# A change to a kernel

A Trainium2 kernel in raw Bass. Each change is traced through the code before it is run; then its result is given, and at the end why.

## The inputs

The reference program's inputs, by name, type and shape:

~~~text
x: float32 [64, 64, 256]
cond_512: float32 [64, 128]
L0_cond_down_project: float32 [256, 64]
L0_cond_down_gamma: float32 [128, 64]
L0_cond_down_beta: float32 [128, 64]
L0_cond_up_project: float32 [64, 256]
L0_cond_up_gamma: float32 [128, 256]
L0_cond_up_beta: float32 [128, 256]
L1_cond_weight: float32 [256, 256]
L1_cond_bias: float32 [256]
L1_cond_affine_w: float32 [256, 128]
L1_cond_affine_b: float32 [256]
~~~

## The kernel

This version passes the check below.

~~~python
from collections import namedtuple
from contextlib import ExitStack
import concourse.bass as bass
from concourse import mybir
ALU = mybir.AluOpType
ACT = mybir.ActivationFunctionType
F32 = mybir.dt.float32
F32R = mybir.dt.float32r
P = 128
Tile = namedtuple("Tile", "n parity half")
CLAMP = 256.0
EPS = 1e-8
def bass_cond_resid(nc, x, cond, down_project, down_gamma, down_beta, up_project, up_gamma, up_beta,
                    weight, bias, affine_w, affine_b, out):
    B, S, D = x.shape
    H = down_project.shape[1]
    C = cond.shape[1]
    DC = D // P
    T = 512
    TB = T // S
    TILES = B * S // T
    TJ = T // P
    HT = T // 2
    HB = TB // 2
    GAIN = float(C) ** -0.5
    WARM = 8
    assert H == P // 2 and C == P and DC == 2 and TILES >= 8 and TILES % 2 == 0
    x_tiles = x.rearrange("b s d -> (b s) d").rearrange("(t j p) d -> t p j d", p=P, j=TJ)
    out_tiles = out.rearrange("b s d -> (b s) d").rearrange("(t j p) d -> t p j d", p=P, j=TJ)
    with ExitStack() as ctx:
        def sb(name, shape, dt=F32):
            return ctx.enter_context(nc.sbuf_tensor(name, shape, dt))
        def psum(name, shape):
            return ctx.enter_context(nc.psum_tensor(name, shape, F32))
        def sem(name):
            return ctx.enter_context(nc.semaphore(name))
        ident = sb("ident", [P, P])
        ones = sb("ones", [P, H])
        ones_r = sb("ones_r", [P, P], F32R)
        cond_sb = sb("cond_sb", [B, C])
        condT = sb("condT", [C, B])
        dp_sb = sb("dp_sb", [P, DC, H])
        dgb_sb = sb("dgb_sb", [C, 2, H])
        up_sb = sb("up_sb", [P, D])
        up_hi = sb("up_hi", [P, D], F32R)
        up_lo = sb("up_lo", [P, D], F32R)
        ugb_sb = sb("ugb_sb", [C, 2, D])
        w_sb = sb("w_sb", [P, DC, D])
        wT = sb("wT", [P, DC, D])
        wT_sq = sb("wT_sq", [P, DC, D])
        aff_sb = sb("aff_sb", [P, DC, C])
        affT = sb("affT", [C, D])
        vec_rows = sb("vec_rows", [2 * DC, P])
        vec_cols = sb("vec_cols", [P, 2 * DC])
        down_tab = sb("down_tab", [P, 2, TILES, HB])
        up_tab = sb("up_tab", [P, 2, DC, B])
        style = sb("style", [P, DC, B])
        style_sq = sb("style_sq", [P, DC, B])
        demod = sb("demod", [P, DC, B])
        dm_q = sb("dm_q", [P, DC, B])
        dm_r = sb("dm_r", [P, DC, B])
        dm_t = sb("dm_t", [P, DC, B])
        x_nat = sb("x_nat", [P, 2, TJ, D])
        xT = sb("xT", [P, 2, DC, T])
        sum_sc = sb("sum_sc", [P, HT])
        act_hl = sb("act_hl", [P, 2, T], F32R)
        act_sum = sb("act_sum", [P, T])
        off_sc = sb("off_sc", [P, DC, T])
        x2 = sb("x2", [P, TILES, DC, T])
        xm = sb("xm", [P, 2, DC, T])
        z = sb("z", [P, 2, DC, T])
        out_nat = sb("out_nat", [P, TILES, TJ, D])
        ps_io = psum("ps_io", [P, 2 * T])
        ps_down = psum("ps_down", [P, 2, HT])
        pre = ps_down[:, 0]
        ps_sum = psum("ps_sum", [P, T])
        ps_up = psum("ps_up", [P, DC, T])
        ps_y = psum("ps_y", [P, DC, T])
        x_loaded = [sem(f"x_loaded{i}") for i in range(2)]
        out_stored = sem("out_stored")
        cond_in, dp_in, dgb_in, up_in = sem("cond_in"), sem("dp_in"), sem("dgb_in"), sem("up_in")
        ugb_in, w_in, aff_in, vec_in = sem("ugb_in"), sem("w_in"), sem("aff_in"), sem("vec_in")
        zeroed, ident_ready, ones_ready = sem("zeroed"), sem("ident_ready"), sem("ones_ready")
        condT_ps, condT_sb = sem("condT_ps"), sem("condT_sb")
        dtab_ps, dtab_sb = sem("dtab_ps"), sem("dtab_sb")
        utab_ps, utab_sb = sem("utab_ps"), sem("utab_sb")
        affT_ps, affT_sb = sem("affT_ps"), sem("affT_sb")
        wT_ps, wT_sb, wsq_ready = sem("wT_ps"), sem("wT_sb"), sem("wsq_ready")
        style_ps, style_sb, ssq_ready = sem("style_ps"), sem("style_sb"), sem("ssq_ready")
        norm_ps, norm_ready, root_done, newton = sem("norm_ps"), sem("norm_ready"), sem("root_done"), sem("newton")
        up_hi_ready, up_lo_ready = sem("up_hi_ready"), sem("up_lo_ready")
        xT_ps, xT_sb, x_doubled = sem("xT_ps"), sem("xT_sb"), sem("x_doubled")
        down_ps, down_scaled, pre_ready = sem("down_ps"), sem("down_scaled"), sem("pre_ready")
        hi_ready, lo_ready = sem("hi_ready"), sem("lo_ready")
        up_ps, up_scaled, up_added, act_sum_ready = sem("up_ps"), sem("up_scaled"), sem("up_added"), sem("act_sum_ready")
        off_scaled, x2_ready, xm_ready = sem("off_scaled"), sem("x2_ready"), sem("xm_ready")
        end_off_scaled, end_x2_ready, end_xm_ready = sem("end_off_scaled"), sem("end_x2_ready"), sem("end_xm_ready")
        y_ps = [sem(f"y_ps{c}") for c in range(DC)]
        y_scaled = [sem(f"y_scaled{c}") for c in range(DC)]
        y_capped = [sem(f"y_capped{c}") for c in range(DC)]
        z_ready = [sem(f"z_ready{c}") for c in range(DC)]
        z_ps, out_ready = sem("z_ps"), sem("out_ready")
        FIRST = 3
        PAIRS = (TILES - 1 - FIRST) // 2
        def steps(eng, step):
            def peeled(k):
                def tile(lag):
                    n = k - lag
                    return Tile(n, n % 2, n // 2) if 0 <= n < TILES else None
                step(tile, k)
            for k in range(FIRST):
                peeled(k)
            with eng.Fori(0, PAIRS) as pair:
                for u in range(2):
                    def tile(lag):
                        k = FIRST + u - lag
                        return Tile(2 * pair + k, k % 2, pair + k // 2)
                    step(tile, None)
            for k in range(FIRST + 2 * PAIRS, TILES + 3):
                peeled(k)
        def wait(eng, s, count):
            if not isinstance(count, int) or count > 0:
                eng.wait_ge(s, count)
        def at_end(t):
            return isinstance(t.n, int) and t.n == TILES - 1
        def per_batch(table):
            return table.unsqueeze(3).to_broadcast([P, table.shape[1], table.shape[2], S])
        def by_batch(tile):
            return tile.rearrange("p c (b s) -> p c b s", s=S)
        block = ctx.enter_context(nc.Block())
        @block.sync
        def _(sp):
            def load(n, parity):
                wait(sp, xT_ps, n - 1)
                sp.dma_start(x_nat[:, parity], x_tiles[n]).then_inc(x_loaded[parity], 16)
            load(0, 0)
            sp.dma_start(cond_sb[:], cond).then_inc(cond_in, 16)
            sp.dma_start(dp_sb[:], down_project.rearrange("(c p) h -> p c h", p=P)).then_inc(dp_in, 16)
            sp.dma_start(dgb_sb[:, 0], down_gamma).then_inc(dgb_in, 16)
            sp.dma_start(dgb_sb[:, 1], down_beta).then_inc(dgb_in, 16)
            load(1, 1)
            with sp.Fori(1, TILES // 2) as pair:
                for parity in range(2):
                    load(2 * pair + parity, parity)
            with sp.Fori(0, TILES) as n:
                sp.wait_ge(out_ready, n + 2)
                sp.dma_start(out_tiles[n], out_nat[:, n]).then_inc(out_stored, 16)
            sp.wait_ge(out_stored, 16 * TILES)
        @block.scalar
        def _(act):
            act.wait_ge(condT_ps, 1)
            act.activation(condT[:], ps_sum[:, 0:B], ACT.Copy).then_inc(condT_sb, 1)
            act.sem_inc(out_ready, 1)
            def evacuate_xT(t):
                act.wait_ge(xT_ps, t.n + 1)
                wait(act, down_ps, t.n - 1)
                act.activation(xT[:, t.parity].rearrange("p c t -> p (c t)"), ps_io[:], ACT.Copy).then_inc(xT_sb, 1)
            def double(t):
                act.activation(x2[:, t.n].rearrange("p c t -> p (c t)"), ps_io[:], ACT.Copy,
                               scale=2.0).then_inc(x_doubled, 1)
            def relu_high(t):
                act.wait_ge(pre_ready, t.n + 1)
                wait(act, up_ps, t.n - 1)
                act.activation(act_hl[0:H, t.parity, 0:HT], pre[0:H], ACT.Relu)
                act.activation(act_hl[H:P, t.parity, HT:T], pre[H:P], ACT.Relu).then_inc(hi_ready, 1)
            def evacuate_sum(t):
                act.wait_ge(up_ps, t.n + 1)
                wait(act, off_scaled, t.n)
                act.activation(act_sum[:], ps_sum[:], ACT.Copy).then_inc(act_sum_ready, 1)
            def evacuate_out(t):
                act.wait_ge(z_ps, t.n + 1)
                act.activation(out_nat[:, t.n].rearrange("p j d -> p (j d)"), ps_io[:], ACT.Copy).then_inc(out_ready, 1)
            def styles():
                act.wait_ge(affT_sb, 1)
                act.wait_ge(style_ps, 1)
                for c in range(DC):
                    last = act.activation(style[:, c], ps_sum[:, c * B:(c + 1) * B], ACT.Identity,
                                          bias=vec_cols[:, c:c + 1], scale=GAIN)
                last.then_inc(style_sb, 1)
            def evacuate_weight():
                act.wait_ge(wT_ps, 1)
                act.activation(wT[:].rearrange("p c o -> p (c o)"), ps_y[:, 0], ACT.Copy).then_inc(wT_sb, 1)
            def root():
                act.wait_ge(norm_ready, 1)
                act.activation(dm_t[:], dm_q[:], ACT.Sqrt).then_inc(root_done, 1)
            def demodulate(t, c):
                act.wait_ge(y_ps[c], t.n + 1)
                for b in range(TB):
                    tokens = ps_y[:, c, b * S:(b + 1) * S]
                    last = act.activation(tokens, tokens, ACT.Identity, bias=vec_cols[:, DC + c:DC + c + 1],
                                          scale=demod[:, c, bass.ds(t.n * TB + b, 1)])
                last.then_inc(y_scaled[c], 1)
            def step(tile, first):
                if first in (1, 2):
                    evacuate_sum(tile(1))
                if tile(-1):
                    evacuate_xT(tile(-1))
                if tile(1) and first not in (1, 2):
                    evacuate_sum(tile(1))
                if tile(0):
                    relu_high(tile(0))
                if first == 0:
                    styles()
                    evacuate_weight()
                if first == 1:
                    root()
                if tile(-1):
                    double(tile(-1))
                if first == 2:
                    act.wait_ge(newton, 5)
                if tile(2):
                    demodulate(tile(2), 0)
                if tile(3):
                    evacuate_out(tile(3))
            evacuate_xT(Tile(0, 0, 0))
            act.wait_ge(affT_ps, 1)
            act.activation(affT[:], ps_up[:, 1, 0:D], ACT.Copy)
            act.activation(vec_cols[:], ps_up[:, 1, D:D + 2 * DC], ACT.Copy).then_inc(affT_sb, 1)
            double(Tile(0, 0, 0))
            act.wait_ge(up_in, 32)
            act.activation(up_hi[:], up_sb[:], ACT.Copy).then_inc(up_hi_ready, 1)
            steps(act, step)
        @block.vector
        def _(dve):
            dve.memset(ones[:], 1.0)
            dve.memset(ones_r[:].bitcast(F32), 1.0).then_inc(ones_ready, 1)
            dve.wait_ge(dtab_ps, 1)
            for g in range(2):
                for half in range(2):
                    rows = slice(half * H, (half + 1) * H)
                    src = ps_y[rows, 1, g * B:(g + 1) * B].rearrange("p (t b) -> p t b", b=TB)
                    last = dve.tensor_copy(down_tab[rows, g], src[:, :, half * HB:(half + 1) * HB])
            last.then_inc(dtab_sb, 1)
            def tables():
                dve.wait_ge(utab_ps, 1)
                dve.tensor_copy(up_tab[:].rearrange("p g c b -> p (g c b)"), ps_up[:, 0, 0:2 * DC * B]).then_inc(utab_sb, 1)
                dve.wait_ge(utab_sb, 1)
            def add_eps():
                dve.wait_ge(norm_ps, 1)
                dve.tensor_scalar(dm_q[:].rearrange("p c b -> p (c b)"), ps_y[:, 1, 0:DC * B], EPS, None,
                                  ALU.add).then_inc(norm_ready, 1)
            def demodulation():
                dve.wait_ge(root_done, 1)
                dve.reciprocal(dm_r[:], dm_t[:]).then_inc(newton, 1)
                dve.wait_ge(newton, 1)
                dve.tensor_tensor(dm_t[:], dm_r[:], dm_r[:], ALU.mult).then_inc(newton, 1)
                dve.wait_ge(newton, 2)
                dve.tensor_tensor(dm_q[:], dm_t[:], dm_q[:], ALU.mult).then_inc(newton, 1)
                dve.wait_ge(newton, 3)
                dve.tensor_scalar(dm_t[:], dm_q[:], -0.5, 1.5, ALU.mult, ALU.add).then_inc(newton, 1)
                dve.wait_ge(newton, 4)
                dve.tensor_tensor(demod[:], dm_t[:], dm_r[:], ALU.mult).then_inc(newton, 1)
                dve.wait_ge(newton, 5)
            def scale_down(t):
                dve.wait_ge(down_ps, t.n + 1)
                wait(dve, pre_ready, t.n)
                for g, scaled in ((1, sum_sc[:]), (0, pre)):
                    tab = down_tab[:, g, t.n, :].unsqueeze(2).to_broadcast([P, HB, S])
                    last = dve.tensor_tensor(scaled.rearrange("p (b s) -> p b s", s=S),
                                             ps_down[:, g].rearrange("p (b s) -> p b s", s=S), tab, ALU.mult)
                last.then_inc(down_scaled, 1)
            def sum_down(t):
                dve.wait_ge(down_scaled, t.n + 1)
                dve.tensor_tensor(pre, pre, sum_sc[:], ALU.add).then_inc(pre_ready, 1)
            def relu_low(t):
                dve.wait_ge(hi_ready, t.n + 1)
                dve.scalar_tensor_tensor(out=act_hl[H:P, t.parity, 0:HT], in0=pre[0:H], scalar=0.0,
                                         in1=act_hl[0:H, t.parity, 0:HT].bitcast(F32), op0=ALU.max, op1=ALU.subtract)
                dve.scalar_tensor_tensor(out=act_hl[0:H, t.parity, HT:T], in0=pre[H:P], scalar=0.0,
                                         in1=act_hl[H:P, t.parity, HT:T].bitcast(F32), op0=ALU.max,
                                         op1=ALU.subtract).then_inc(lo_ready, 1)
            def scale_up(t):
                dve.wait_ge(up_ps, t.n + 1)
                dve.tensor_tensor(by_batch(ps_up[:]), by_batch(ps_up[:]), per_batch(up_tab[:, 0, :, bass.ds(t.n * TB, TB)]),
                                  ALU.mult).then_inc(up_scaled, 1)
            def add_up(t):
                dve.wait_ge(up_scaled, t.n + 1)
                dve.wait_ge(x_doubled, t.n + 1)
                dve.tensor_tensor(x2[:, t.n], ps_up[:], x2[:, t.n], ALU.add).then_inc(up_added, 1)
            def offset_share(t):
                dve.wait_ge(act_sum_ready, t.n + 1)
                dve.tensor_tensor(ps_sum[:].rearrange("p (b s) -> p b s", s=S),
                                  ps_sum[:].rearrange("p (b s) -> p b s", s=S),
                                  up_tab[:, 1, 1, t.n * TB:(t.n + 1) * TB].unsqueeze(2).to_broadcast([P, TB, S]),
                                  ALU.mult).then_inc(end_off_scaled, 1)
            def modulate_share(t):
                dve.wait_ge(end_off_scaled, 1)
                dve.wait_ge(up_added, t.n + 1)
                dve.tensor_tensor(x2[:, t.n, 1], ps_sum[:], x2[:, t.n, 1], ALU.add).then_inc(end_x2_ready, 1)
                dve.wait_ge(end_x2_ready, 1)
                wait(dve, y_ps[DC - 1], t.n - 1)
                dve.tensor_tensor(xm[:, t.parity, 1].rearrange("p (b s) -> p b s", s=S),
                                  x2[:, t.n, 1].rearrange("p (b s) -> p b s", s=S),
                                  style[:, 1, t.n * TB:(t.n + 1) * TB].unsqueeze(2).to_broadcast([P, TB, S]),
                                  ALU.mult).then_inc(end_xm_ready, 1)
            def demodulate(t, c):
                dve.wait_ge(y_ps[c], t.n + 1)
                tab = demod[:, c, bass.ds(t.n * TB, TB)].unsqueeze(2).to_broadcast([P, TB, S])
                tokens = ps_y[:, c].rearrange("p (b s) -> p b s", s=S)
                dve.tensor_tensor(tokens, tokens, tab, ALU.mult).then_inc(y_scaled[c], 1)
            def cap(t, c):
                dve.wait_ge(y_scaled[c], t.n + 1)
                shift = vec_cols[:, DC + c:DC + c + 1] if c == 1 else 0.0
                dve.tensor_scalar(ps_y[:, c], ps_y[:, c], shift, CLAMP, ALU.add, ALU.min).then_inc(y_capped[c], 1)
            def finish(t, c):
                dve.wait_ge(y_capped[c], t.n + 1)
                dve.scalar_tensor_tensor(out=z[:, t.parity, c], in0=ps_y[:, c], scalar=-CLAMP, in1=x2[:, t.n, c],
                                         op0=ALU.max, op1=ALU.add).then_inc(z_ready[c], 1)
            def step(tile, first):
                if first == 0:
                    dve.wait_ge(dtab_sb, 1)
                if first in (1, 2):
                    scale_up(tile(1))
                    add_up(tile(1))
                if tile(0):
                    scale_down(tile(0))
                if tile(3):
                    cap(tile(3), 1)
                if tile(0):
                    sum_down(tile(0))
                if tile(3):
                    finish(tile(3), 1)
                if first == 0:
                    tables()
                if first == 1:
                    add_eps()
                if first in (0, 1):
                    relu_low(tile(0))
                if tile(1) and first not in (1, 2):
                    scale_up(tile(1))
                    if at_end(tile(1)):
                        offset_share(tile(1))
                    add_up(tile(1))
                    if at_end(tile(1)):
                        modulate_share(tile(1))
                if first == 1:
                    demodulation()
                if tile(0) and first not in (0, 1):
                    relu_low(tile(0))
                if tile(2):
                    demodulate(tile(2), 1)
                    cap(tile(2), 0)
                    finish(tile(2), 0)
            steps(dve, step)
        @block.gpsimd
        def _(pool):
            pool.memset(ident[:], 0.0).then_inc(zeroed, 1)
            pool.wait_ge(zeroed, 1)
            pool.affine_select(out=ident[:], in_=ident[:], compare_op=ALU.not_equal, fill=1.0, base=0,
                               pattern=[[-1, P]], channel_multiplier=1).then_inc(ident_ready, 1)
            pool.dma_start(aff_sb[:], affine_w.rearrange("(c p) w -> p c w", p=P)).then_inc(aff_in, 16)
            pool.dma_start(vec_rows[0:DC], affine_b.rearrange("(c p) -> c p", p=P)).then_inc(vec_in, 16)
            pool.dma_start(vec_rows[DC:2 * DC], bias.rearrange("(c p) -> c p", p=P)).then_inc(vec_in, 16)
            pool.dma_start(up_sb[0:H, :], up_project).then_inc(up_in, 16)
            pool.dma_start(up_sb[H:P, :], up_project).then_inc(up_in, 16)
            pool.dma_start(ugb_sb[:, 0], up_gamma).then_inc(ugb_in, 16)
            pool.dma_start(ugb_sb[:, 1], up_beta).then_inc(ugb_in, 16)
            pool.dma_start(w_sb[:], weight.rearrange("(o p) c -> p o c", p=P)).then_inc(w_in, 16)
            def share(t):
                return 1 if at_end(t) else DC
            def weights():
                pool.wait_ge(up_hi_ready, 1)
                pool.tensor_tensor(up_lo[:], up_sb[:], up_hi[:].bitcast(F32), ALU.subtract).then_inc(up_lo_ready, 1)
                pool.wait_ge(style_sb, 1)
                pool.tensor_tensor(style_sq[:], style[:], style[:], ALU.mult).then_inc(ssq_ready, 1)
                pool.wait_ge(wT_sb, 1)
                pool.tensor_tensor(wT_sq[:], wT[:], wT[:], ALU.mult).then_inc(wsq_ready, 1)
                pool.wait_ge(utab_sb, 1)
            def offset(t):
                pool.wait_ge(act_sum_ready, t.n + 1)
                wait(pool, x2_ready, t.n)
                chunks = share(t)
                sums = by_batch(act_sum[:].unsqueeze(1).to_broadcast([P, chunks, T]))
                pool.tensor_tensor(by_batch(off_sc[:, 0:chunks]), sums,
                                   per_batch(up_tab[:, 1, 0:chunks, bass.ds(t.n * TB, TB)]),
                                   ALU.mult).then_inc(off_scaled, 1)
                pool.wait_ge(off_scaled, t.n + 1)
                pool.wait_ge(up_added, t.n + 1)
                pool.tensor_tensor(x2[:, t.n, 0:chunks], x2[:, t.n, 0:chunks], off_sc[:, 0:chunks],
                                   ALU.add).then_inc(x2_ready, 1)
            def modulate(t):
                pool.wait_ge(x2_ready, t.n + 1)
                wait(pool, y_ps[DC - 1], t.n - 1)
                chunks = share(t)
                pool.tensor_tensor(by_batch(xm[:, t.parity, 0:chunks]), by_batch(x2[:, t.n, 0:chunks]),
                                   per_batch(style[:, 0:chunks, bass.ds(t.n * TB, TB)]), ALU.mult).then_inc(xm_ready, 1)
            def step(tile, first):
                if first == 0:
                    weights()
                if tile(1):
                    offset(tile(1))
                    modulate(tile(1))
            steps(pool, step)
        @block.tensor
        def _(pe):
            def transpose_in(t):
                pe.wait_ge(x_loaded[t.parity], 16 * (t.half + 1))
                wait(pe, x_doubled, t.n)
                wait(pe, out_ready, t.n - 3)
                for c in range(DC):
                    for j in range(TJ):
                        last = pe.transpose(ps_io[:, c * T + j * P:c * T + (j + 1) * P],
                                            x_nat[:, t.parity, j, c * P:(c + 1) * P], ident[:])
                last.then_inc(xT_ps, 1)
            def down(t):
                pe.wait_ge(xT_sb, t.n + 1)
                wait(pe, hi_ready, t.n)
                wait(pe, lo_ready, t.n)
                for g in range(2):
                    for c in range(DC):
                        for half in range(2):
                            last = pe.matmul(ps_down[half * H:(half + 1) * H, g],
                                             dp_sb[:, c] if g == 0 else ones[:],
                                             xT[:, t.parity, c, half * HT:(half + 1) * HT],
                                             start=(c == 0), stop=(c == DC - 1))
                last.then_inc(down_ps, 1)
            def up(t):
                pe.wait_ge(hi_ready, t.n + 1)
                pe.wait_ge(lo_ready, t.n + 1)
                wait(pe, up_added, t.n)
                wait(pe, act_sum_ready, t.n)
                for c in range(DC):
                    pe.matmul(ps_up[:, c], up_hi[:, c * P:(c + 1) * P], act_hl[:, t.parity], start=True, stop=False)
                    pe.matmul(ps_up[:, c], up_lo[:, c * P:(c + 1) * P], act_hl[:, t.parity], start=False, stop=True)
                pe.matmul(ps_sum[:], ones_r[:], act_hl[:, t.parity], start=True, stop=True).then_inc(up_ps, 1)
            def linear(t, o):
                pe.wait_ge(xm_ready, t.n + 1)
                if at_end(t):
                    pe.wait_ge(end_xm_ready, 1)
                wait(pe, z_ready[o], t.n)
                for c in range(DC):
                    last = pe.matmul(ps_y[:, o], wT[:, c, o * P:(o + 1) * P], xm[:, t.parity, c],
                                     start=(c == 0), stop=(c == DC - 1))
                last.then_inc(y_ps[o], 1)
            def transpose_out(t):
                pe.wait_ge(x_doubled, min(t.n + 5, TILES) if isinstance(t.n, int) else t.n + 5)
                pe.wait_ge(out_ready, t.n + 1)
                for c in range(DC):
                    pe.wait_ge(z_ready[c], t.n + 1)
                    for j in range(TJ):
                        last = pe.transpose(ps_io[:, j * D + c * P:j * D + (c + 1) * P],
                                            z[:, t.parity, c, j * P:(j + 1) * P], ident[:])
                last.then_inc(z_ps, 1)
            def keep_busy(count):
                for _ in range(count):
                    pe.matmul(ps_y[:, 0, 0:P], ident[:], ident[:], start=True, stop=True)
            pe.wait_ge(ident_ready, 1)
            keep_busy(WARM)
            pe.wait_ge(cond_in, 16)
            pe.transpose(ps_sum[:, 0:B], cond_sb[:], ident[0:B, 0:B]).then_inc(condT_ps, 1)
            transpose_in(Tile(0, 0, 0))
            pe.wait_ge(condT_sb, 1)
            pe.wait_ge(dgb_in, 32)
            for g in range(2):
                for half in range(2):
                    last = pe.matmul(ps_y[half * H:(half + 1) * H, 1, g * B:(g + 1) * B], dgb_sb[:, g], condT[:],
                                     start=True, stop=True)
            last.then_inc(dtab_ps, 1)
            pe.wait_ge(aff_in, 16)
            pe.wait_ge(vec_in, 32)
            for c in range(DC):
                pe.transpose(ps_up[:, 1, c * P:(c + 1) * P], aff_sb[:, c], ident[:])
            pe.transpose(ps_up[:, 1, D:D + 2 * DC], vec_rows[:], ident[0:2 * DC, 0:2 * DC]).then_inc(affT_ps, 1)
            def tables():
                pe.wait_ge(ugb_in, 32)
                for g in range(2):
                    for c in range(DC):
                        last = pe.matmul(ps_up[:, 0, (g * DC + c) * B:(g * DC + c + 1) * B],
                                         ugb_sb[:, g, c * P:(c + 1) * P], condT[:], start=True, stop=True)
                last.then_inc(utab_ps, 1)
                pe.wait_ge(affT_sb, 1)
                for c in range(DC):
                    last = pe.matmul(ps_sum[:, c * B:(c + 1) * B], affT[:, c * P:(c + 1) * P], condT[:],
                                     start=True, stop=True)
                last.then_inc(style_ps, 1)
            def transpose_weight():
                pe.wait_ge(w_in, 16)
                for c in range(DC):
                    for o in range(DC):
                        last = pe.transpose(ps_y[:, 0, c * D + o * P:c * D + (o + 1) * P],
                                            w_sb[:, o, c * P:(c + 1) * P], ident[:])
                last.then_inc(wT_ps, 1)
            def norms():
                pe.wait_ge(wsq_ready, 1)
                pe.wait_ge(ssq_ready, 1)
                pe.wait_ge(dtab_sb, 1)
                for o in range(DC):
                    for c in range(DC):
                        last = pe.matmul(ps_y[:, 1, o * B:(o + 1) * B], wT_sq[:, c, o * P:(o + 1) * P],
                                         style_sq[:, c], start=(c == 0), stop=(c == DC - 1))
                last.then_inc(norm_ps, 1)
            def step(tile, first):
                if first == 0:
                    pe.wait_ge(dp_in, 16)
                    pe.wait_ge(ones_ready, 1)
                if first == 1:
                    pe.wait_ge(up_lo_ready, 1)
                    pe.wait_ge(utab_sb, 1)
                    pe.wait_ge(style_sb, 1)
                if first in (1, 2):
                    up(tile(1))
                if tile(0):
                    down(tile(0))
                if tile(-1):
                    transpose_in(tile(-1))
                if first == 0:
                    tables()
                    transpose_weight()
                if first == 1:
                    norms()
                    keep_busy(6)
                if tile(1) and first not in (1, 2):
                    up(tile(1))
                if first == 2:
                    pe.wait_ge(wT_sb, 1)
                    pe.wait_ge(norm_ready, 1)
                if tile(2):
                    for o in range(DC):
                        linear(tile(2), o)
                if tile(3):
                    transpose_out(tile(3))
            steps(pe, step)
_INS = ['x', 'cond_512', 'L0_cond_down_project', 'L0_cond_down_gamma', 'L0_cond_down_beta', 'L0_cond_up_project',
        'L0_cond_up_gamma', 'L0_cond_up_beta', 'L1_cond_weight', 'L1_cond_bias', 'L1_cond_affine_w',
        'L1_cond_affine_b']
_OUTS = [((64, 64, 256), 'float32')]
def kernel(**inputs):
    import numpy as _np
    import concourse.bacc as _bacc
    from concourse import mybir as _mybir
    from concourse.bass_utils import run_bass_kernel_spmd as _run
    nc = _bacc.Bacc("TRN2", target_bir_lowering=False, num_devices=1)
    arrays, args = {}, []
    for name in _INS:
        a = _np.ascontiguousarray(inputs[name])
        arrays[f"in_{name}_dram"] = a
        args.append(nc.dram_tensor(f"in_{name}_dram", a.shape, _mybir.dt.from_np(a.dtype), kind="ExternalInput").ap())
    for i, (shape, dtype) in enumerate(_OUTS):
        dt = _mybir.dt.from_np(_np.dtype(dtype))
        args.append(nc.dram_tensor(f"out_{i}_dram", shape, dt, kind="ExternalOutput").ap())
    bass_cond_resid(nc, *args)
    r = _run(nc, [arrays], core_ids=[0])
    return r.results[0]["out_0_dram"]
~~~

## The check

Each version is built for the chip and then run in the instruction-level simulator with its race detector on. The run must end, and the outputs must be finite and agree with the reference within bounds. A version can fail by a data race, a semaphore race, a deadlock, NaN or inf, wrong values, a read of memory that it has not written, or a refusal by the build. The simulator fills memory that was never written with NaN and refuses most reads of bytes that still belong to an earlier tile. The race detector takes semaphore waits and drains, with what follows from them, as order. Queue order serves between TensorE's matmuls and transposes, except in the row-tile case below; on another engine it does not order a compute instruction's write after an earlier compute instruction's read, whatever the distance. It also counts as data races, when nothing orders them, two engines on one PSUM bank and 32-partition quadrant, reads included; two matmuls from different row tiles of one tiling mode into one bank and quadrant; and two Pool instructions in which different Q7 cores both read or both write the same 16 partitions, the cores being counted from each operand's start partition. A wait on an engine's compute instruction covers its earlier compute instructions. Most reads of SBUF or PSUM bytes last written under another tensor's name are refused, padding included.

## Change 1, to the kernel above

~~~diff
--- before.py
+++ after.py
@@ -102,31 +102,36 @@
         z_ps, out_ready = sem("z_ps"), sem("out_ready")
         FIRST = 3
         PAIRS = (TILES - 1 - FIRST) // 2
-        def steps(eng, step):
-            def peeled(k):
-                def tile(lag):
-                    n = k - lag
-                    return Tile(n, n % 2, n // 2) if 0 <= n < TILES else None
-                step(tile, k)
-            for k in range(FIRST):
-                peeled(k)
+        LAST = TILES - 1
+        assert FIRST + 2 * PAIRS == LAST
+        def at(n):
+            return Tile(n, n % 2, n // 2)
+        def steady(eng, step):
             with eng.Fori(0, PAIRS) as pair:
                 for u in range(2):
                     def tile(lag):
                         k = FIRST + u - lag
                         return Tile(2 * pair + k, k % 2, pair + k // 2)
-                    step(tile, None)
-            for k in range(FIRST + 2 * PAIRS, TILES + 3):
-                peeled(k)
+                    step(tile)
         def wait(eng, s, count):
             if not isinstance(count, int) or count > 0:
                 eng.wait_ge(s, count)
-        def at_end(t):
-            return isinstance(t.n, int) and t.n == TILES - 1
+        def shared(t):
+            return isinstance(t.n, int) and t.n >= TILES - 2
+        def shares(t):
+            return t.n - (TILES - 3)
         def per_batch(table):
             return table.unsqueeze(3).to_broadcast([P, table.shape[1], table.shape[2], S])
         def by_batch(tile):
             return tile.rearrange("p c (b s) -> p c b s", s=S)
+        def chunk_by_batch(chunk):
+            return chunk.rearrange("p (b s) -> p b s", s=S)
+        def chunk_per_batch(table):
+            return table.unsqueeze(2).to_broadcast([P, table.shape[1], S])
+        def y_bank(t, c):
+            if isinstance(t.n, int) and t.n == LAST:
+                return ps_down[:].rearrange("p g t -> p (g t)") if c == 0 else ps_sum[:]
+            return ps_y[:, c]
         block = ctx.enter_context(nc.Block())
         @block.sync
         def _(sp):
@@ -142,10 +147,14 @@
             with sp.Fori(1, TILES // 2) as pair:
                 for parity in range(2):
                     load(2 * pair + parity, parity)
-            with sp.Fori(0, TILES) as n:
+            with sp.Fori(0, LAST) as n:
                 sp.wait_ge(out_ready, n + 2)
                 sp.dma_start(out_tiles[n], out_nat[:, n]).then_inc(out_stored, 16)
-            sp.wait_ge(out_stored, 16 * TILES)
+            for part in range(2):
+                sp.wait_ge(out_ready, TILES + 1 + part)
+                blocks = slice(part * TJ // 2, (part + 1) * TJ // 2)
+                sp.dma_start(out_tiles[LAST][:, blocks], out_nat[:, LAST, blocks]).then_inc(out_stored, 16)
+            sp.wait_ge(out_stored, 16 * (TILES + 1))
         @block.scalar
         def _(act):
             act.wait_ge(condT_ps, 1)
@@ -170,6 +179,10 @@
             def evacuate_out(t):
                 act.wait_ge(z_ps, t.n + 1)
                 act.activation(out_nat[:, t.n].rearrange("p j d -> p (j d)"), ps_io[:], ACT.Copy).then_inc(out_ready, 1)
+            def evacuate_last(part):
+                act.wait_ge(z_ps, TILES + part)
+                act.activation(out_nat[:, LAST, part * TJ // 2:(part + 1) * TJ // 2].rearrange("p j d -> p (j d)"),
+                               ps_io[:, part * T:(part + 1) * T], ACT.Copy).then_inc(out_ready, 1)
             def styles():
                 act.wait_ge(affT_sb, 1)
                 act.wait_ge(style_ps, 1)
@@ -190,36 +203,48 @@
                     last = act.activation(tokens, tokens, ACT.Identity, bias=vec_cols[:, DC + c:DC + c + 1],
                                           scale=demod[:, c, bass.ds(t.n * TB + b, 1)])
                 last.then_inc(y_scaled[c], 1)
-            def step(tile, first):
-                if first in (1, 2):
-                    evacuate_sum(tile(1))
-                if tile(-1):
-                    evacuate_xT(tile(-1))
-                if tile(1) and first not in (1, 2):
-                    evacuate_sum(tile(1))
-                if tile(0):
-                    relu_high(tile(0))
-                if first == 0:
-                    styles()
-                    evacuate_weight()
-                if first == 1:
-                    root()
-                if tile(-1):
-                    double(tile(-1))
-                if first == 2:
-                    act.wait_ge(newton, 5)
-                if tile(2):
-                    demodulate(tile(2), 0)
-                if tile(3):
-                    evacuate_out(tile(3))
-            evacuate_xT(Tile(0, 0, 0))
+            evacuate_xT(at(0))
             act.wait_ge(affT_ps, 1)
             act.activation(affT[:], ps_up[:, 1, 0:D], ACT.Copy)
             act.activation(vec_cols[:], ps_up[:, 1, D:D + 2 * DC], ACT.Copy).then_inc(affT_sb, 1)
-            double(Tile(0, 0, 0))
+            double(at(0))
             act.wait_ge(up_in, 32)
             act.activation(up_hi[:], up_sb[:], ACT.Copy).then_inc(up_hi_ready, 1)
-            steps(act, step)
+            evacuate_xT(at(1))
+            relu_high(at(0))
+            styles()
+            evacuate_weight()
+            double(at(1))
+            evacuate_sum(at(0))
+            evacuate_xT(at(2))
+            relu_high(at(1))
+            root()
+            double(at(2))
+            evacuate_sum(at(1))
+            evacuate_xT(at(3))
+            relu_high(at(2))
+            double(at(3))
+            act.wait_ge(newton, 5)
+            demodulate(at(0), 0)
+            def step(tile):
+                evacuate_xT(tile(-1))
+                evacuate_sum(tile(1))
+                relu_high(tile(0))
+                double(tile(-1))
+                demodulate(tile(2), 0)
+                evacuate_out(tile(3))
+            steady(act, step)
+            evacuate_sum(at(LAST - 1))
+            relu_high(at(LAST))
+            demodulate(at(LAST - 2), 0)
+            evacuate_sum(at(LAST))
+            evacuate_out(at(LAST - 3))
+            demodulate(at(LAST - 1), 0)
+            demodulate(at(LAST - 1), 1)
+            evacuate_out(at(LAST - 2))
+            evacuate_out(at(LAST - 1))
+            for part in range(2):
+                evacuate_last(part)
         @block.vector
         def _(dve):
             dve.memset(ones[:], 1.0)
@@ -279,69 +304,112 @@
                 dve.tensor_tensor(x2[:, t.n], ps_up[:], x2[:, t.n], ALU.add).then_inc(up_added, 1)
             def offset_share(t):
                 dve.wait_ge(act_sum_ready, t.n + 1)
-                dve.tensor_tensor(ps_sum[:].rearrange("p (b s) -> p b s", s=S),
-                                  ps_sum[:].rearrange("p (b s) -> p b s", s=S),
-                                  up_tab[:, 1, 1, t.n * TB:(t.n + 1) * TB].unsqueeze(2).to_broadcast([P, TB, S]),
+                dve.tensor_tensor(chunk_by_batch(ps_sum[:]), chunk_by_batch(ps_sum[:]),
+                                  chunk_per_batch(up_tab[:, 1, 1, t.n * TB:(t.n + 1) * TB]),
                                   ALU.mult).then_inc(end_off_scaled, 1)
-            def modulate_share(t):
-                dve.wait_ge(end_off_scaled, 1)
+            def add_share(t):
+                dve.wait_ge(end_off_scaled, shares(t))
                 dve.wait_ge(up_added, t.n + 1)
                 dve.tensor_tensor(x2[:, t.n, 1], ps_sum[:], x2[:, t.n, 1], ALU.add).then_inc(end_x2_ready, 1)
-                dve.wait_ge(end_x2_ready, 1)
+            def modulate_share(t):
+                dve.wait_ge(end_x2_ready, shares(t))
                 wait(dve, y_ps[DC - 1], t.n - 1)
-                dve.tensor_tensor(xm[:, t.parity, 1].rearrange("p (b s) -> p b s", s=S),
-                                  x2[:, t.n, 1].rearrange("p (b s) -> p b s", s=S),
-                                  style[:, 1, t.n * TB:(t.n + 1) * TB].unsqueeze(2).to_broadcast([P, TB, S]),
+                dve.tensor_tensor(chunk_by_batch(xm[:, t.parity, 1]), chunk_by_batch(x2[:, t.n, 1]),
+                                  chunk_per_batch(style[:, 1, t.n * TB:(t.n + 1) * TB]),
                                   ALU.mult).then_inc(end_xm_ready, 1)
             def demodulate(t, c):
                 dve.wait_ge(y_ps[c], t.n + 1)
-                tab = demod[:, c, bass.ds(t.n * TB, TB)].unsqueeze(2).to_broadcast([P, TB, S])
-                tokens = ps_y[:, c].rearrange("p (b s) -> p b s", s=S)
-                dve.tensor_tensor(tokens, tokens, tab, ALU.mult).then_inc(y_scaled[c], 1)
-            def cap(t, c):
+                tokens = chunk_by_batch(y_bank(t, c))
+                dve.tensor_tensor(tokens, tokens, chunk_per_batch(demod[:, c, bass.ds(t.n * TB, TB)]),
+                                  ALU.mult).then_inc(y_scaled[c], 1)
+            def cap(t, c, biased):
                 dve.wait_ge(y_scaled[c], t.n + 1)
-                shift = vec_cols[:, DC + c:DC + c + 1] if c == 1 else 0.0
-                dve.tensor_scalar(ps_y[:, c], ps_y[:, c], shift, CLAMP, ALU.add, ALU.min).then_inc(y_capped[c], 1)
+                dve.tensor_scalar(y_bank(t, c), y_bank(t, c), 0.0 if biased else vec_cols[:, DC + c:DC + c + 1], CLAMP,
+                                  ALU.add, ALU.min).then_inc(y_capped[c], 1)
             def finish(t, c):
                 dve.wait_ge(y_capped[c], t.n + 1)
-                dve.scalar_tensor_tensor(out=z[:, t.parity, c], in0=ps_y[:, c], scalar=-CLAMP, in1=x2[:, t.n, c],
+                dve.scalar_tensor_tensor(out=z[:, t.parity, c], in0=y_bank(t, c), scalar=-CLAMP, in1=x2[:, t.n, c],
                                          op0=ALU.max, op1=ALU.add).then_inc(z_ready[c], 1)
-            def step(tile, first):
-                if first == 0:
-                    dve.wait_ge(dtab_sb, 1)
-                if first in (1, 2):
-                    scale_up(tile(1))
-                    add_up(tile(1))
-                if tile(0):
-                    scale_down(tile(0))
-                if tile(3):
-                    cap(tile(3), 1)
-                if tile(0):
-                    sum_down(tile(0))
-                if tile(3):
-                    finish(tile(3), 1)
-                if first == 0:
-                    tables()
-                if first == 1:
-                    add_eps()
-                if first in (0, 1):
-                    relu_low(tile(0))
-                if tile(1) and first not in (1, 2):
-                    scale_up(tile(1))
-                    if at_end(tile(1)):
-                        offset_share(tile(1))
-                    add_up(tile(1))
-                    if at_end(tile(1)):
-                        modulate_share(tile(1))
-                if first == 1:
-                    demodulation()
-                if tile(0) and first not in (0, 1):
-                    relu_low(tile(0))
-                if tile(2):
-                    demodulate(tile(2), 1)
-                    cap(tile(2), 0)
-                    finish(tile(2), 0)
-            steps(dve, step)
+            def last_chunk():
+                c = DC - 1
+                dve.wait_ge(y_ps[c], TILES)
+                halves = [slice(part * HT, (part + 1) * HT) for part in range(2)]
+                for part in range(2):
+                    tokens = chunk_by_batch(y_bank(at(LAST), c)[:, halves[part]])
+                    first = LAST * TB + part * HB
+                    dve.tensor_tensor(tokens, tokens, chunk_per_batch(demod[:, c, first:first + HB]),
+                                      ALU.mult).then_inc(y_scaled[c], 1)
+                for part in range(2):
+                    tokens = y_bank(at(LAST), c)[:, halves[part]]
+                    dve.wait_ge(y_scaled[c], TILES + part)
+                    dve.tensor_scalar(tokens, tokens, vec_cols[:, DC + c:DC + c + 1], CLAMP, ALU.add,
+                                      ALU.min).then_inc(y_capped[c], 1)
+                for part in range(2):
+                    dve.wait_ge(y_capped[c], TILES + part)
+                    dve.scalar_tensor_tensor(out=z[:, LAST % 2, c, halves[part]],
+                                             in0=y_bank(at(LAST), c)[:, halves[part]], scalar=-CLAMP,
+                                             in1=x2[:, LAST, c, halves[part]], op0=ALU.max,
+                                             op1=ALU.add).then_inc(z_ready[c], 1)
+            dve.wait_ge(dtab_sb, 1)
+            scale_down(at(0))
+            sum_down(at(0))
+            tables()
+            relu_low(at(0))
+            scale_up(at(0))
+            add_up(at(0))
+            scale_down(at(1))
+            sum_down(at(1))
+            add_eps()
+            relu_low(at(1))
+            demodulation()
+            scale_up(at(1))
+            add_up(at(1))
+            scale_down(at(2))
+            sum_down(at(2))
+            relu_low(at(2))
+            demodulate(at(0), 1)
+            cap(at(0), 0, biased=True)
+            cap(at(0), 1, biased=False)
+            finish(at(0), 0)
+            def step(tile):
+                scale_down(tile(0))
+                finish(tile(3), 1)
+                sum_down(tile(0))
+                scale_up(tile(1))
+                add_up(tile(1))
+                relu_low(tile(0))
+                demodulate(tile(2), 1)
+                cap(tile(2), 0, biased=True)
+                cap(tile(2), 1, biased=False)
+                finish(tile(2), 0)
+            steady(dve, step)
+            scale_down(at(LAST))
+            finish(at(LAST - 3), 1)
+            sum_down(at(LAST))
+            scale_up(at(LAST - 1))
+            offset_share(at(LAST - 1))
+            add_up(at(LAST - 1))
+            relu_low(at(LAST))
+            add_share(at(LAST - 1))
+            cap(at(LAST - 2), 0, biased=True)
+            modulate_share(at(LAST - 1))
+            finish(at(LAST - 2), 0)
+            demodulate(at(LAST - 2), 1)
+            cap(at(LAST - 2), 1, biased=False)
+            finish(at(LAST - 2), 1)
+            scale_up(at(LAST))
+            offset_share(at(LAST))
+            add_up(at(LAST))
+            add_share(at(LAST))
+            modulate_share(at(LAST))
+            cap(at(LAST - 1), 0, biased=True)
+            cap(at(LAST - 1), 1, biased=True)
+            finish(at(LAST - 1), 0)
+            finish(at(LAST - 1), 1)
+            demodulate(at(LAST), 0)
+            cap(at(LAST), 0, biased=False)
+            finish(at(LAST), 0)
+            last_chunk()
         @block.gpsimd
         def _(pool):
             pool.memset(ident[:], 0.0).then_inc(zeroed, 1)
@@ -357,7 +425,7 @@
             pool.dma_start(ugb_sb[:, 1], up_beta).then_inc(ugb_in, 16)
             pool.dma_start(w_sb[:], weight.rearrange("(o p) c -> p o c", p=P)).then_inc(w_in, 16)
             def share(t):
-                return 1 if at_end(t) else DC
+                return 1 if shared(t) else DC
             def weights():
                 pool.wait_ge(up_hi_ready, 1)
                 pool.tensor_tensor(up_lo[:], up_sb[:], up_hi[:].bitcast(F32), ALU.subtract).then_inc(up_lo_ready, 1)
@@ -384,13 +452,17 @@
                 chunks = share(t)
                 pool.tensor_tensor(by_batch(xm[:, t.parity, 0:chunks]), by_batch(x2[:, t.n, 0:chunks]),
                                    per_batch(style[:, 0:chunks, bass.ds(t.n * TB, TB)]), ALU.mult).then_inc(xm_ready, 1)
-            def step(tile, first):
-                if first == 0:
-                    weights()
-                if tile(1):
-                    offset(tile(1))
-                    modulate(tile(1))
-            steps(pool, step)
+            weights()
+            for n in range(FIRST - 1):
+                offset(at(n))
+                modulate(at(n))
+            def step(tile):
+                offset(tile(1))
+                modulate(tile(1))
+            steady(pool, step)
+            for n in range(LAST - 1, TILES):
+                offset(at(n))
+                modulate(at(n))
         @block.tensor
         def _(pe):
             def transpose_in(t):
@@ -422,15 +494,21 @@
                 for c in range(DC):
                     pe.matmul(ps_up[:, c], up_hi[:, c * P:(c + 1) * P], act_hl[:, t.parity], start=True, stop=False)
                     pe.matmul(ps_up[:, c], up_lo[:, c * P:(c + 1) * P], act_hl[:, t.parity], start=False, stop=True)
+                if shared(t) and shares(t) > 1:
+                    pe.wait_ge(end_x2_ready, shares(t) - 1)
                 pe.matmul(ps_sum[:], ones_r[:], act_hl[:, t.parity], start=True, stop=True).then_inc(up_ps, 1)
             def linear(t, o):
-                pe.wait_ge(xm_ready, t.n + 1)
-                if at_end(t):
-                    pe.wait_ge(end_xm_ready, 1)
-                wait(pe, z_ready[o], t.n)
-                for c in range(DC):
-                    last = pe.matmul(ps_y[:, o], wT[:, c, o * P:(o + 1) * P], xm[:, t.parity, c],
-                                     start=(c == 0), stop=(c == DC - 1))
+                if not isinstance(t.n, int) or t.n < LAST:
+                    wait(pe, z_ready[o], t.n)
+                elif o == 1:
+                    pe.wait_ge(end_x2_ready, shares(t))
+                for i, c in enumerate(reversed(range(DC)) if shared(t) else range(DC)):
+                    if c == 0:
+                        pe.wait_ge(xm_ready, t.n + 1)
+                    elif shared(t):
+                        pe.wait_ge(end_xm_ready, shares(t))
+                    last = pe.matmul(y_bank(t, o), wT[:, c, o * P:(o + 1) * P], xm[:, t.parity, c],
+                                     start=(i == 0), stop=(i == DC - 1))
                 last.then_inc(y_ps[o], 1)
             def transpose_out(t):
                 pe.wait_ge(x_doubled, min(t.n + 5, TILES) if isinstance(t.n, int) else t.n + 5)
@@ -441,14 +519,24 @@
                         last = pe.transpose(ps_io[:, j * D + c * P:j * D + (c + 1) * P],
                                             z[:, t.parity, c, j * P:(j + 1) * P], ident[:])
                 last.then_inc(z_ps, 1)
-            def keep_busy(count):
+            def transpose_last():
+                pe.wait_ge(out_ready, LAST + 1)
+                pe.wait_ge(z_ready[0], TILES)
+                for part in range(2):
+                    pe.wait_ge(z_ready[1], TILES + part)
+                    for c in range(DC):
+                        for j in range(part * TJ // 2, (part + 1) * TJ // 2):
+                            last = pe.transpose(ps_io[:, j * D + c * P:j * D + (c + 1) * P],
+                                                z[:, LAST % 2, c, j * P:(j + 1) * P], ident[:])
+                    last.then_inc(z_ps, 1)
+            def keep_busy(count, bank):
                 for _ in range(count):
-                    pe.matmul(ps_y[:, 0, 0:P], ident[:], ident[:], start=True, stop=True)
+                    pe.matmul(bank[:, 0:P], ident[:], ident[:], start=True, stop=True)
             pe.wait_ge(ident_ready, 1)
-            keep_busy(WARM)
+            keep_busy(WARM, ps_y[:, 0])
             pe.wait_ge(cond_in, 16)
             pe.transpose(ps_sum[:, 0:B], cond_sb[:], ident[0:B, 0:B]).then_inc(condT_ps, 1)
-            transpose_in(Tile(0, 0, 0))
+            transpose_in(at(0))
             pe.wait_ge(condT_sb, 1)
             pe.wait_ge(dgb_in, 32)
             for g in range(2):
@@ -489,37 +577,48 @@
                         last = pe.matmul(ps_y[:, 1, o * B:(o + 1) * B], wT_sq[:, c, o * P:(o + 1) * P],
                                          style_sq[:, c], start=(c == 0), stop=(c == DC - 1))
                 last.then_inc(norm_ps, 1)
-            def step(tile, first):
-                if first == 0:
-                    pe.wait_ge(dp_in, 16)
-                    pe.wait_ge(ones_ready, 1)
-                if first == 1:
-                    pe.wait_ge(up_lo_ready, 1)
-                    pe.wait_ge(utab_sb, 1)
-                    pe.wait_ge(style_sb, 1)
-                if first in (1, 2):
-                    up(tile(1))
-                if tile(0):
-                    down(tile(0))
-                if tile(-1):
-                    transpose_in(tile(-1))
-                if first == 0:
-                    tables()
-                    transpose_weight()
-                if first == 1:
-                    norms()
-                    keep_busy(6)
-                if tile(1) and first not in (1, 2):
-                    up(tile(1))
-                if first == 2:
-                    pe.wait_ge(wT_sb, 1)
-                    pe.wait_ge(norm_ready, 1)
-                if tile(2):
-                    for o in range(DC):
-                        linear(tile(2), o)
-                if tile(3):
-                    transpose_out(tile(3))
-            steps(pe, step)
+            pe.wait_ge(dp_in, 16)
+            pe.wait_ge(ones_ready, 1)
+            down(at(0))
+            transpose_in(at(1))
+            tables()
+            transpose_weight()
+            pe.wait_ge(up_lo_ready, 1)
+            pe.wait_ge(utab_sb, 1)
+            pe.wait_ge(style_sb, 1)
+            up(at(0))
+            down(at(1))
+            transpose_in(at(2))
+            norms()
+            pe.wait_ge(wT_sb, 1)
+            keep_busy(6, ps_y[:, 0])
+            up(at(1))
+            down(at(2))
+            transpose_in(at(3))
+            pe.wait_ge(norm_ready, 1)
+            for o in range(DC):
+                linear(at(0), o)
+            def step(tile):
+                down(tile(0))
+                transpose_in(tile(-1))
+                up(tile(1))
+                for o in range(DC):
+                    linear(tile(2), o)
+                transpose_out(tile(3))
+            steady(pe, step)
+            down(at(LAST))
+            up(at(LAST - 1))
+            for o in range(DC):
+                linear(at(LAST - 2), o)
+            up(at(LAST))
+            transpose_out(at(LAST - 3))
+            for o in range(DC):
+                linear(at(LAST - 1), o)
+            transpose_out(at(LAST - 2))
+            for o in range(DC):
+                linear(at(LAST), o)
+            transpose_out(at(LAST - 1))
+            transpose_last()
 _INS = ['x', 'cond_512', 'L0_cond_down_project', 'L0_cond_down_gamma', 'L0_cond_down_beta', 'L0_cond_up_project',
         'L0_cond_up_gamma', 'L0_cond_up_beta', 'L1_cond_weight', 'L1_cond_bias', 'L1_cond_affine_w',
         'L1_cond_affine_b']
~~~

### Trace

1. Hunks in order.
   - Helpers: `steps` becomes `steady`. `LAST`, `at`, `shared`, `shares`, `chunk_by_batch`, `chunk_per_batch` and `y_bank` are new; `y_bank` puts tile 7's outputs in `ps_down` (c=0) and `ps_sum` (c=1).
   - SP: seven looped stores, then tile 7 in two halves. `out_stored` ends at 16*9.
   - ACT: `evacuate_last`, an unrolled prologue and epilogue, and `demodulate(at(6), 1)`.
   - DVE: `add_share` is split from `modulate_share`; `cap` gets `biased`; `last_chunk` and unrolled ends are new.
   - Pool: `share` is 1 for tiles 6 and 7.
   - PE: a new wait in `up`, changed waits and chunk order in `linear`, plus `transpose_last`, a `keep_busy` bank argument and unrolled ends.

2. Constants: TILES=8, LAST=7, FIRST=3, PAIRS=2, so the assert reads 3+4=7. The loop covers k=3..6: tile(-1) is 4..7, tile(0) 3..6, tile(1) 2..5, tile(2) 1..4, tile(3) 0..3. The prologues cover evacuation 0..3, down 0..2, up 0..1 and linear 0. The epilogues cover down 7, up 6..7, linear 5..7 and out 4..7. Pool runs 0,1, then 2..5, then 6,7. Every tile occurs once.

3. Prologue. ACT and DVE keep the old k=0,1,2 order, except that `cap(at(0), 1)` now precedes `finish(at(0), 0)`. It waits for `y_scaled[1] >= 1`, which DVE itself produced just before. PE's `wait_ge(wT_sb, 1)` moves ahead of `keep_busy(6, ...)`, so the bank-0 writes follow ACT's read of the weights. `norm_ready` still precedes `linear(at(0), 1)`. No prologue wait is lost.

4. Does any DVE write in the steady body lose its order? `finish(tile(3), 1)` waits for `y_capped[1]`, produced one step earlier. PE rewrites bank 1 only after `z_ready[1] >= n`. The earlier cap does not alter those counts.

5. `ps_sum` between tiles 6 and 7. `offset_share(6)` waits for `act_sum_ready >= 7`, so ACT's read is over. `add_share(6)` waits for `end_off_scaled >= 1` and raises `end_x2_ready` to 1. PE's sum matmul of `up(7)` waits for `end_x2_ready >= 7-5-1 = 1`. Can this cycle? DVE reaches `add_share(6)` after `scale_up(6)`, `add_up(6)` and `relu_low(7)`. These need `up_ps` 7 and `hi_ready` 8; PE issues `up(6)` earlier, and ACT's `relu_high(7)` needs only `pre_ready` 8 and `up_ps` 6. There is no cycle.

6. `linear(7, 0)` writes `ps_down` with no `z_ready` wait. Earlier users are `scale_down(7)`, `sum_down(7)`, `relu_high(7)` and `relu_low(7)`. PE's `up(7)` waited for `hi_ready >= 8` and `lo_ready >= 8`, which cover them all. The tensor is 2*256*4 = 2048 bytes, one bank. Its matmul has `start=(i == 0)`; per the Trainium skill's PSUM page, that clears the bits of the bank in the quadrants written, here all four. The old half-partition groups cannot leak in.

7. `linear(7, 1)` writes `ps_sum`. The `elif o == 1` branch waits for `end_x2_ready >= 2`, raised by `add_share(7)`, the last reader. ACT's `evacuate_sum(7)` precedes `offset_share(7)` through `act_sum_ready >= 8`. The later DVE writes in `last_chunk` follow through `y_ps[1] >= 8`. The bank has one user at a time.

8. Split work on `x2` and `xm`. For tiles 6 and 7 Pool handles chunk 0, DVE chunk 1. `add_share` follows `add_up` through `up_added >= n+1`. `modulate_share(6)` overwrites `xm[:,0,1]` after `y_ps[1] >= 5`, so `linear(4)` is finished; tile 7 waits for 6, so `linear(5)` is finished. In `linear(6)` the reversed loop takes c=1 after `end_xm_ready >= 1`, then c=0 after `xm_ready >= 7`; tile 7 uses 2 and 8. Both chunks are present, and start and stop follow `i`.

9. `act_sum` and `off_sc`: `evacuate_sum(7)` waits for `off_scaled >= 7`, meaning Pool has read tile 6's sums. DVE's share reads `ps_sum`, not `act_sum`. `off_sc` keeps the `x2_ready` wait.

10. Question: `y_scaled[1]` now has two incrementing engines. DVE makes 1..6, ACT makes 7 in `demodulate(6, 1)`, DVE makes 8 and 9. ACT waits for `y_ps[1] >= 7`; that `linear(6, 1)` waited for `z_ready[1] >= 6`, whose `finish(5, 1)` follows a cap that waited for `y_scaled[1] >= 6`. DVE's eighth increment follows `cap(6, 1)`, which waited for 7. On `y_scaled[0]`, ACT makes 1..7 and DVE makes 8 after `cap(6, 0)` waited for 7. All increments are ordered.

11. Bias once per tile: ACT adds it for chunk 0 up to tile 6 and for chunk 1 of tile 6, each capped with `biased=True`. DVE adds it in `cap` for chunk 1 up to tile 5 and both chunks of tile 7. The values agree with the former arithmetic.

12. `z` reuse. `finish(6)` needs `linear(6)`, placed after `transpose_out(4)` on PE; `finish(7)` needs `linear(7)`, placed after `transpose_out(5)`. The skill's TensorE page states that matmuls complete in program order, so each `y_ps` increment also covers the earlier transpose's read. Tile 5 similarly follows `transpose_out(3)`.

13. Last halves. `last_chunk` slices columns 0:256 and 256:512, with demod columns 56:60 and 60:64. Its waits on `y_scaled[1]` and `y_capped[1]` are 8, then 9. `z_ready[1]` reaches 8, then 9. `transpose_last` takes j=0,1 into ps_io columns 0:512, then j=2,3 into 512:1024, so ACT's read of half 0 and PE's write of half 1 use different banks. `z_ps` becomes 8, 9, matching `TILES + part`.

14. `out_ready` starts with one extra increment. Tiles 0..6 bring it to 8, which `transpose_last` awaits as `LAST + 1`; the halves bring 9 and 10, the values SP waits for. Stores total 9*16=144. `x_doubled >= 8` was already awaited in `transpose_out(6)`.

15. Epilogue progress. PE: down 7, up 6, linear 5, up 7, out 4, linear 6, out 5, linear 7, out 6, last.
   - ACT's `evacuate_sum(7)` needs `up_ps` 8 before `evacuate_out(4)`; PE has up 7 before out 4.
   - DVE's `cap(5, 0)` needs ACT `demodulate(5, 0)`, whose `linear(5, 0)` needs `z_ready[0]` 5 and `xm_ready` 6, both available.
   - DVE's `scale_up(7)` follows `finish(5, 1)` and needs only up 7.
   - `linear(6)` needs `z_ready` 6, already made. ACT's two demodulations of tile 6 precede `evacuate_out(5)`, and PE's out 5 needs only `out_ready` 6.
   
   Each wait is met by an earlier item.

16. Operand rules: each new DVE tensor_tensor has one PSUM input beside an SBUF table or `x2`; Pool touches SBUF only; PSUM writes are fp32. No buffer grows. Forecast: no fault is found. The riskiest access is `linear(7, 1)` into `ps_sum`, closed by `pe.wait_ge(end_x2_ready, shares(t))`; the two-engine `y_scaled[1]` comes next, closed by the `z_ready` chain.

Verdict before the run: it passes the check (chance of passing: 90 in 100).

### Result

The version passed the check.

## Why change 1 passed

A near version failed with a data race:

~~~text
PsumBankConflict: PSUM bank conflict (core 0): PE WRITE(ps_sum) and the earlier DVE READ(ps_sum) both use PSUM bank 3, partitions 0-31, and nothing orders them: the earlier instruction is DVE instruction #94 and engine PE is only synchronized with DVE instructions through #93.
Prior Instruction I-637 : DVE TensorTensor wait:S[up_added]>=7 out=[dt.float32@x2_set+6656:[[8192, 128], [1, 512]]] in=[dt.float32@ps_sum_set:[[512, 128], [1, 512]], dt.float32@x2_set+6656:[[8192, 128], [1, 512]]] op=AluOpType.add  update:S[end_x2_ready]++1
[cut]
~~~

From that version to this one:

~~~diff
--- before.py
+++ after.py
@@ -495,4 +495,6 @@
                     pe.matmul(ps_up[:, c], up_hi[:, c * P:(c + 1) * P], act_hl[:, t.parity], start=True, stop=False)
                     pe.matmul(ps_up[:, c], up_lo[:, c * P:(c + 1) * P], act_hl[:, t.parity], start=False, stop=True)
+                if shared(t) and shares(t) > 1:
+                    pe.wait_ge(end_x2_ready, shares(t) - 1)
                 pe.matmul(ps_sum[:], ones_r[:], act_hl[:, t.parity], start=True, stop=True).then_inc(up_ps, 1)
             def linear(t, o):
~~~

The easiest place to break is `ps_sum` between tiles 6 and 7. The old kernel shared only tile 7 (`at_end`), so no later `up` rewrote the bank while DVE used it. Now `shared(t)` takes in tile 6: `offset_share(at(LAST - 1))` multiplies in `ps_sum` and `add_share(at(LAST - 1))` reads it, while PE goes on to `up(at(LAST))`.

The other waits of `up(7)` are `hi_ready` 8, `lo_ready` 8, `up_added` 7 and `act_sum_ready` 7. None covers `add_share(6)`, which DVE issues after `relu_low(at(LAST))`.

The near version lacked only `pe.wait_ge(end_x2_ready, shares(t) - 1)`. Its message names the DVE read that updates `end_x2_ready`, at `x2_set+6656` = 6*1024+512, so tile 6, chunk 1. PE was synchronized only through #93, likely the second half of `relu_low(7)`, and the read is #94. The message does not print the PE instruction; it is likely the sum matmul of `up(7)`.

The added line waits for 2-1 = 1, exactly that read's increment. The deciding rule is the checker's, and the PSUM skill page agrees: two engines on one bank and quadrant need an order, reads included. `linear(7, 1)` is guarded likewise by `end_x2_ready` 2.

On a chip. No chip run of this version is shown, and a pass in the simulator leaves that open.

The trace in hindsight. The forecast was right. Step 5 decided it: it computed the awaited value 1, tied it to `add_share(6)` and showed that no cycle arises. Step 11 is false in "DVE adds it in `cap` for ... both chunks of tile 7": chunk 1 of tile 7 gets its bias in the `tensor_scalar` of `last_chunk`; the sum is unchanged. Step 15 is false in "PE's out 5 needs only `out_ready` 6": `transpose_out` also waits for `x_doubled` 8 and both `z_ready[c]` 6, all met by then. Step 16 is false in "each new DVE tensor_tensor has one PSUM input": the one in `modulate_share`, now also run for tile 6, reads `x2` and `style`, both in SBUF; it breaks no operand rule. The pass settles, for the simulator, the two-engine increments of `y_scaled[1]` in step 10 and the reuse of `ps_down` in step 6.

To carry over. When in-place work in a PSUM bank is extended from the last tile to an earlier one, list the last reader on each engine and check that the next tile's matmul into that bank waits, directly or through another engine's wait, for an increment on that read or on a later compute instruction or drain of its engine.
